# A change to a kernel

A Trainium2 kernel in Tile for eight cores. Each change is traced through the code before it is run; then its result is given, and at the end why.

## The reference

~~~python
import numpy as np
import jax
import jax.numpy as jnp
def _softmax(x, axis=-1):
    return jax.nn.softmax(x, axis=axis)
def _gelu(x):
    return jax.nn.gelu(x, approximate=True)
def _silu(x):
    return jax.nn.silu(x)
def _sigmoid(x):
    return jax.nn.sigmoid(x)
def _layernorm(x, axis=-1, eps=1e-05):
    m = jnp.mean(x, axis=axis, keepdims=True)
    v = jnp.var(x, axis=axis, keepdims=True)
    return (x - m) / jnp.sqrt(v + eps)
def _scatter_add(tgt, idx, src, axis=0):
    return tgt.at[idx].add(src)
def _segment_sum(src, seg, n):
    return jax.ops.segment_sum(src, seg, n)
kernel_name = 'mk_xattn_seq_d1_seqx_r8_24beea'
def setup_float32(seed: int=0):
    np.random.seed(seed)
    _w = jnp.asarray
    def _rec_inputs():
        import jax
        import jax.numpy as jnp
        _rk = jax.random.key(0)
        x = -0.000719 + 1.001 * jax.random.normal(jax.random.fold_in(_rk, 1), (4, 256, 160), jnp.float32)
        _lenS = 256 - jax.random.randint(jax.random.fold_in(_rk, 7), (4,), 0, max(1, 256 // 4) + 1, jnp.int32)
        _lenS2 = 1601 - jax.random.randint(jax.random.fold_in(_rk, 8), (4,), 0, max(1, 1601 // 4) + 1, jnp.int32)
        _ctx_2048P = jax.random.normal(jax.random.fold_in(_rk, 11), (4, 16, 256), jnp.float32)
        _ctx_2048c = jax.random.dirichlet(jax.random.fold_in(_rk, 511), 0.3 * jnp.ones((16,), jnp.float32), (4, 1601))
        _ctx_2048t = jnp.einsum('bsk,bkd->bsd', _ctx_2048c, _ctx_2048P)
        _ctx_2048t = _ctx_2048t * jax.lax.rsqrt(jnp.mean(jnp.square(_ctx_2048t)) + 1e-12) * 0.953939
        ctx_2048 = 0.00257118 + 0.99863 * (_ctx_2048t + 0.3 * jax.random.normal(jax.random.fold_in(_rk, 611), (4, 1601, 256), jnp.float32))
        fside_S_0 = jax.random.uniform(jax.random.fold_in(_rk, 12), (256,), jnp.float32, 0.0, 0.999706)
        return (x, ctx_2048, fside_S_0)
    x, ctx_2048, fside_S_0 = _rec_inputs()
    def _L0_xattn_setup():
        import jax, jax.numpy as jnp
        import numpy as np
        HEADS = 20
        NUM_TOKENS = 4
        IP_SCALE = 1.0
        SEM_SCALE = 0.5
        RESCALE = 1.0
        EPS = 1e-12
        def _l2norm(x, axis=-1):
            n = jnp.sqrt(jnp.sum(x * x, axis=axis, keepdims=True))
            return x / jnp.maximum(n, EPS)
        key = jax.random.key(0)
        ks = jax.random.split(key, 10)
        B, S, C = (2, 128, 160)
        T, E = (81, 256)
        inp = {'hidden_states': jax.random.normal(ks[0], (B, S, C), jnp.float32), 'encoder_hidden_states': jax.random.normal(ks[1], (B, T, E), jnp.float32), 'spatial_mask': jax.random.uniform(ks[2], (S,), jnp.float32), 'W_q': jax.random.normal(ks[3], (C, C), jnp.float32) * C ** (-0.5), 'W_k': jax.random.normal(ks[4], (E, C), jnp.float32) * E ** (-0.5), 'W_v': jax.random.normal(ks[5], (E, C), jnp.float32) * E ** (-0.5), 'W_k_ip': jax.random.normal(ks[6], (E, C), jnp.float32) * E ** (-0.5), 'W_v_ip': jax.random.normal(ks[7], (E, C), jnp.float32) * E ** (-0.5), 'W_out': jax.random.normal(ks[8], (C, C), jnp.float32) * C ** (-0.5), 'b_out': jnp.zeros((C,), jnp.float32)}
        return inp
    _L0_xattn_all = _L0_xattn_setup()
    _L0_xattn_in = {k: v for k, v in _L0_xattn_all.items() if k in ('W_q', 'W_k', 'W_v', 'W_k_ip', 'W_v_ip', 'W_out', 'b_out')}
    del _L0_xattn_all
    return {'x': x, 'ctx_2048': ctx_2048, 'fside_S_0': fside_S_0, 'L0_xattn_W_q': _L0_xattn_in['W_q'], 'L0_xattn_W_k': _L0_xattn_in['W_k'], 'L0_xattn_W_v': _L0_xattn_in['W_v'], 'L0_xattn_W_k_ip': _L0_xattn_in['W_k_ip'], 'L0_xattn_W_v_ip': _L0_xattn_in['W_v_ip'], 'L0_xattn_W_out': _L0_xattn_in['W_out'], 'L0_xattn_b_out': _L0_xattn_in['b_out']}
def reference_float32(x, ctx_2048, fside_S_0, L0_xattn_W_q, L0_xattn_W_k, L0_xattn_W_v, L0_xattn_W_k_ip, L0_xattn_W_v_ip, L0_xattn_W_out, L0_xattn_b_out):
    import jax
    import jax.numpy as jnp
    def _L0_xattn_ref(hidden_states, encoder_hidden_states, spatial_mask, W_q, W_k, W_v, W_k_ip, W_v_ip, W_out, b_out):
        import jax, jax.numpy as jnp
        import numpy as np
        HEADS = 20
        NUM_TOKENS = 4
        IP_SCALE = 1.0
        SEM_SCALE = 0.5
        RESCALE = 1.0
        EPS = 1e-12
        def _l2norm(x, axis=-1):
            n = jnp.sqrt(jnp.sum(x * x, axis=axis, keepdims=True))
            return x / jnp.maximum(n, EPS)
        B, S, C = hidden_states.shape
        H = HEADS
        Dh = C // H
        attn_scale = Dh ** (-0.5)
        residual = hidden_states
        text_ehs = encoder_hidden_states[:, :-NUM_TOKENS]
        ip_ehs = encoder_hidden_states[:, -NUM_TOKENS:]
        def heads(x):
            return x.reshape(B, -1, H, Dh).transpose(0, 2, 1, 3)
        q = heads(hidden_states @ W_q)
        k_t = heads(text_ehs @ W_k)
        v_t = heads(text_ehs @ W_v)
        scores_t = jnp.einsum('bhsd,bhtd->bhst', q, k_t) * attn_scale
        probs_t = jax.nn.softmax(scores_t, axis=-1)
        text_out = jnp.einsum('bhst,bhtd->bhsd', probs_t, v_t)
        text_out = text_out.transpose(0, 2, 1, 3).reshape(B, S, C)
        k_ip = heads(ip_ehs @ W_k_ip)
        v_ip = heads(ip_ehs @ W_v_ip)
        attn_scores = jnp.einsum('bhsd,bhnd->bhsn', q, k_ip) * attn_scale
        qsem = jnp.einsum('bhst,bte->bhse', probs_t, text_ehs)
        qsem = _l2norm(qsem)
        ip_n = _l2norm(ip_ehs)
        sem = jnp.einsum('bhse,bne->bhsn', qsem, ip_n)
        sem = jax.lax.stop_gradient(sem)
        fused = attn_scores + SEM_SCALE * sem
        probs_ip = jax.nn.softmax(fused, axis=-1)
        probs_ip = probs_ip * spatial_mask[None, None, :, None]
        ip_out = jnp.einsum('bhsn,bhnd->bhsd', probs_ip, v_ip)
        ip_out = ip_out.transpose(0, 2, 1, 3).reshape(B, S, C)
        out = text_out + IP_SCALE * ip_out
        out = out @ W_out + b_out
        out = out + residual
        return out / RESCALE
    x = _L0_xattn_ref(x, ctx_2048, fside_S_0, L0_xattn_W_q, L0_xattn_W_k, L0_xattn_W_v, L0_xattn_W_k_ip, L0_xattn_W_v_ip, L0_xattn_W_out, L0_xattn_b_out)
    return x
_drawn_inputs = setup_float32
def setup_float32(seed=0):
    import zlib
    import numpy as np
    out = dict(_drawn_inputs(seed))
    spreads = {'L0_xattn_b_out': (0.0, 0.1)}
    factors = {}
    for name, (base, spread) in spreads.items():
        noise = np.random.default_rng([zlib.crc32(name.encode()), seed]).standard_normal(out[name].shape)
        drawn = base * np.exp(spread * noise) if base else spread * noise
        out[name] = jnp.asarray(drawn.astype(out[name].dtype))
    for name, factor in factors.items():
        out[name] = (out[name] * factor).astype(out[name].dtype)
    return out
def setup_inputs():
    return {k: jnp.asarray(v).astype(jnp.bfloat16) for k, v in setup_float32(0).items()}
def reference(**inputs):
    out = reference_float32(**{k: v.astype(jnp.float32) for k, v in inputs.items()})
    return jax.tree.map(lambda v: v.astype(jnp.bfloat16), out)
~~~

## The kernel

This version passes the check below. Parts that the changes do not touch are left out, as marked.

~~~python
import numpy as np
import concourse.bass as bass
import concourse.tile as tile
from concourse import mybir
from concourse.libnrt import PhysicalAddress, get_dma_mask_from_physical, logical_to_physical_core_id
BF = mybir.dt.bfloat16
F32 = mybir.dt.float32
AF = mybir.ActivationFunctionType
OP = mybir.AluOpType
AX = mybir.AxisListType
NG, NJ = 5, 3
NQ = 3
W = 280
UW = 269
SCALE = 8.0 ** -0.5
LN_SCALE = float(2.0 ** 20)
PRE = "fffff a f a a f a f a f a 2 aaa 2 a 2 a 2 3 a 2 aaa 3 3"
POST = ("2 3 3", "3 2", "2 3 3")
LIMIT = 60.0
def input_shard_spec():
    b = ("core_a", "core_b")
    return {"x": (b, None, None), "ctx_2048": (b, None, None),
            "L0_xattn_W_q": (None, "hbm"), "L0_xattn_W_k": (None, "hbm"), "L0_xattn_W_v": (None, "hbm"),
            "L0_xattn_W_k_ip": (None, "hbm"), "L0_xattn_W_v_ip": (None, "hbm"), "L0_xattn_W_out": ("hbm", None)}
def kernel(tc, ins, outs):
    nc = tc.nc
    out = outs[0]
    x, ctx, fs = ins["x"], ins["ctx_2048"], ins["fside_S_0"]
    wq, wk, wv = ins["L0_xattn_W_q"], ins["L0_xattn_W_k"], ins["L0_xattn_W_v"]
    wki, wvi = ins["L0_xattn_W_k_ip"], ins["L0_xattn_W_v_ip"]
    wo, bo = ins["L0_xattn_W_out"], ins["L0_xattn_b_out"]
    from contextlib import ExitStack
    with ExitStack() as es:
        sb = es.enter_context(tc.tile_pool(name="sb", bufs=1))
        wk_pool = es.enter_context(tc.tile_pool(name="wkp", bufs=2))
        ps = es.enter_context(tc.tile_pool(name="ps", bufs=1, space=bass.MemoryType.PSUM))
        vcopy, acopy, pcopy = nc.vector.tensor_copy, nc.scalar.copy, nc.gpsimd.tensor_copy
        def bank(shape, dt=F32, name="bk", tag="ub"):
            return ps.tile(shape, dt, name=name, tag=tag, bufs=2)
        EC = [sb.tile([128, 12, W], BF, name=f"EC{c}") for c in range(2)]
        main = ctx[0, 0:1536, :].rearrange("(p c) e -> p c e", c=12)
        eye = sb.tile([128, 128], BF, name="eye")
        m16 = sb.tile([128, 4, 4], F32, name="m16")
        maskt = sb.tile([128, 4], F32, name="maskt")
        MK = sb.tile([128, 4, 128], BF, name="MK")
        xt = sb.tile([128, 2, 160], BF, name="xt")
        WQ = sb.tile([80, 176], BF, name="WQ")
        WK = sb.tile([128, 176], BF, name="WK")
        WVI = sb.tile([128, 2, 84], BF, name="WVI")
        WKI = sb.tile([128, 176], BF, name="WKI")
        WVP = sb.tile([128, 2, 80], BF, name="WVP")
        WOT = sb.tile([80, 160], BF, name="WOT")
        WW = sb.tile([121, 160], BF, name="WW")
        m80 = sb.tile([80, 10], F32, name="m80")
        eyeh = sb.tile([128, 128], BF, name="eyeh")
        fsb = sb.tile([128, 2], BF, name="fsb")
        tl = sb.tile([65, 256], BF, name="tl")
        ET5 = sb.tile([128, 5, W], BF, name="ET5")
        warm = sb.tile([128, 512], BF, name="warm")
        ones = sb.tile([128, 128], BF, name="ones")
        ET_ = mybir.EngineType
# ... lines 62 to 64 left out
        nc.vector.memset(warm[:], 0.0)
        nc.vector.memset(eye[:], 1.0)
        nc.vector.memset(m16[:], 1.0)
        nc.gpsimd.affine_select(eye[:], eye[:], [[-1, 128]], OP.is_equal, 0.0, base=0, channel_multiplier=1)
        nc.gpsimd.affine_select(m16[:], m16[:], [[-8, 4], [-32, 4]], OP.is_ge, 0.0, base=0, channel_multiplier=1)
        nc.gpsimd.affine_select(m16[:], m16[:], [[8, 4], [32, 4]], OP.is_ge, 0.0, base=7, channel_multiplier=-1)
        nc.vector.tensor_reduce(maskt[:], m16[:], AX.X, OP.add)
        vcopy(MK[:], maskt[:].unsqueeze(2).to_broadcast([128, 4, 128]))
        nc.sync.dma_start(out=xt[:], in_=x[0, :, :].rearrange("(i b k) c -> k i b c", b=2, k=2))
        nc.scalar.dma_start(out=EC[0][:, 0:4, 8:264], in_=main[:, 0:4, :])
        nc.gpsimd.dma_start(out=tl[:], in_=ctx[0, 1536:1601, :])
# ... lines 76 to 80 left out
        for j in range(2):
            nc.sync.dma_start(out=ET5[64 * j:64 * j + 64, :, 8:264],
                              in_=ctx[0, 1536:1600, :].unsqueeze(1).to_broadcast([64, 5, 256]))
        nc.sync.dma_start(out=EC[1][:, :, 8:264], in_=main[:, :, :])
        for k in range(2):
            nc.sync.dma_start(out=fsb[64 * k:64 * k + 64], in_=fs[:].rearrange("(i b k) -> k i b", b=2, k=2)[k])
        nc.sync.dma_start(out=WW[120:121, :], in_=bo[:].rearrange("(a c) -> a c", a=1))
        nc.sync.dma_start(out=WKI[:, 0:160], in_=wki[:, :].rearrange("(p a) c -> p (a c)", a=2))
        nc.sync.dma_start(out=WVP[:], in_=wvi[:, :].rearrange("(p a) c -> p a c", a=2))
        nc.sync.dma_start(out=WOT[:], in_=wo[:, :])
        nc.sync.dma_start(out=WW[40:120, :], in_=wo[:, :])
        nc.vector.memset(WQ[:, 160:176], 0.0)
        nc.vector.memset(WK[:, 160:176], 0.0)
# ... lines 94 to 98 left out
        nc.gpsimd.memset(m80[:], 1.0)
        nc.gpsimd.affine_select(m80[:], m80[:], [[-8, 10]], OP.is_ge, 0.0, base=0, channel_multiplier=1)
        nc.gpsimd.affine_select(m80[:], m80[:], [[8, 10]], OP.is_ge, 0.0, base=7, channel_multiplier=-1)
        nc.gpsimd.tensor_scalar(eyeh[:], eye[:], 0.5, None, OP.mult)
        lnb = sb.tile([128, 2], F32, name="lnb")
        nc.gpsimd.memset(lnb[:, 0:1], 1e-30)
        nc.gpsimd.memset(lnb[:, 1:2], float(0.5 * np.log(LN_SCALE)))
        def rsqrt(ap):
            nc.scalar.activation(ap, ap, AF.Ln, scale=LN_SCALE, bias=lnb[:, 0:1])
            nc.scalar.activation(ap, ap, AF.Exp, scale=-0.5, bias=lnb[:, 1:2])
        wps = bank([128, 512], F32, "wps", "ua")
        def warmup(k, n):
            for _ in range(k):
                nc.tensor.matmul(wps[:, 0:n], warm[:, 0:128], warm[:, 0:n], start=True, stop=True)
        xT = sb.tile([80, 2, 256], BF, name="xT")
        QR = sb.tile([128, NQ, 256], BF, name="QR")
        QB = [sb.tile([128, 4, 128], BF, name=f"QB_{g}") for g in range(NG)]
        ETs = [sb.tile([128, 2, 4, 128], BF, name=f"ET_{s}") for s in range(NJ)]
        KG = sb.tile([128, NQ, NJ, 128], BF, name="KG")
        VT = sb.tile([128, 12, 84], BF, name="VT")
        def qquads(lo, hi, q_ps, copy=vcopy):
            for q in range(lo, hi):
                for a in range(2):
                    for r in range(4):
                        nc.tensor.matmul(q_ps[32 * r:32 * r + 32, q - lo, :], WQ[:, 80 * a + 32 * q:80 * a + 32 * q + 32],
                                         xT[:, a, :], start=(a == 0), stop=(a == 1), tile_position=(0, 32 * r),
                                         skip_group_check=True)
            return lambda: copy(QR[:, lo:hi, :], q_ps)
        def qmask(g):
            q, m = g // 2, 2 * (g % 2)
            for j in range(2):
                nc.vector.tensor_scalar(QB[g][:].rearrange("p (b j) s -> p b j s", b=2)[:, :, j],
                                        QR[:, q, :].rearrange("p (b s) -> p b s", b=2), maskt[:, m + j:m + j + 1], None, OP.mult)
        def transposes(s, tps, engs, halves=(0, 1)):
            for eh in halves:
                for c in range(4):
                    nc.tensor.transpose(tps[eh][:, c, :], EC[0][:, 4 * s + c, 8:264].rearrange("p (e a) -> p a e", a=2)[:, eh, :], eye[:])
            for eh in halves:
                if engs[eh]:
                    engs[eh](ETs[s][:, eh], tps[eh])
        def kproj(s, q0, q1, copy, tag):
            kp = bank([128, q1 - q0, 128], F32, "kp", tag)
            for q in range(q0, q1):
                for eh in range(2):
                    for r in range(4):
                        nc.tensor.matmul(kp[32 * r:32 * r + 32, q - q0, :], WK[:, 80 * eh + 32 * q:80 * eh + 32 * q + 32],
                                         ETs[s][:, eh, r, :], start=(eh == 0), stop=(eh == 1),
                                         tile_position=(0, 32 * r), skip_group_check=True)
            return lambda: copy(KG[:, q0:q1, s, :], kp[:])
        def slots(e, c0, c1):
            ap = EC[e][:, c0:c1, :]
            return bass.AP(tensor=ap.tensor, offset=ap.offset, ap=[ap.ap[0], [W, c1 - c0], [UW, 2], [1, 8]])
        def vproj(c0, tag):
            vp = bank([128, 2, 84], F32, "vp", tag)
            for i in range(2):
                c = c0 + i
                for eh in range(2):
                    nc.tensor.matmul(vp[:, i, :], ETs[c // 4][:, eh, c % 4, :], WVI[:, eh, :],
                                     start=(eh == 0), stop=(eh == 1))
            def evac():
                vcopy(VT[:, c0:c0 + 2, :], vp[:])
                fill_v(0, c0, c0 + 2)
                fill_ip(0, c0, c0 + 2)
            return evac
        def fill_v(g, c0=0, c1=12):
            pcopy(slots(g % 2, c0, c1), VT[:, c0:c1, 16 * g:16 * g + 16].rearrange("p c (k d) -> p c k d", k=2))
        def fill_ip(c, c0=0, c1=12):
            pcopy(EC[c][:, c0:c1, 265:269], VT[:, c0:c1, 80:84])
        PT, PTT, UB = {}, {}, {}
        def scores(g, s):
            sc = ps.tile([128, 4, 512], F32, name="sc", tag="sc", bufs=1)
            for r in range(4):
                nc.tensor.matmul(sc[:, r, :], KG[32 * r:32 * r + 32, g // 2, s, :],
                                 QB[g][32 * r:32 * r + 32].rearrange("p h s -> p (h s)"),
                                 start=True, stop=True, tile_position=(32 * r, 0))
            pt = wk_pool.tile([128, 4, 4, 128], BF, name="pt", tag="pt", bufs=7)
            nc.scalar.activation(pt[:].rearrange("p r h s -> p r (h s)"), sc[:], AF.Exp, scale=SCALE)
            PT[g, s] = pt
        def ubank(g, j):
            if (g, j) in UB:
                return UB[g, j], False
            UB[g, j] = bank([128, 512], F32, f"ub{j}", "ua" if j < 2 else "ub")
            return UB[g, j], True
        def umain(g, s, heads, stop=False):
            for j in heads:
                ub, first = ubank(g, j)
                e = EC[g % 2]
                o = 0 if j % 2 == 0 else 8
                for c in range(4):
                    nc.tensor.matmul(ub[:, 0:UW], PT[g, s][:, c, j, :], e[:, 4 * s + c, o:o + UW],
                                     start=(first and c == 0), stop=(stop and c == 3))
        def utail(g, heads, stops=()):
            first = {u: ubank(g, u)[1] for u in heads}
            for u in heads:
                j, bk = u % 2, u // 2
                nc.tensor.matmul(UB[g, u][:, 0:UW], PTT["t"][64 * j:64 * j + 61, g, 128 * bk:128 * bk + 128],
                                 ET5[64 * j:64 * j + 61, g, 8 * j:8 * j + UW],
                                 start=first[u], stop=u in stops, tile_position=(64 * j, 0))
# ... lines 197 to 210 left out
        ETT = sb.tile([128, 2, 65], BF, name="ETT")
# ... lines 212 to 231 left out
        def tails():
            sc = ps.tile([128, 4, 512], F32, name="sc", tag="sc", bufs=1)
            for g in range(NG):
                r, m = g % 4, 2 * (g % 2)
                nc.tensor.matmul(sc[:, r, 256 * (g // 4):256 * (g // 4) + 256],
                                 KTB[32 * r:32 * r + 32, g // 2, m:m + 2].rearrange("p j t -> p (j t)"),
                                 QR[32 * r:32 * r + 32, g // 2, :],
                                 start=True, stop=True, tile_position=(32 * r, 0))
            ptt = sb.tile([128, NG, 256], BF, name="ptt")
            nc.scalar.activation(ptt[:, 0:4], sc[:, :, 0:256], AF.Exp, scale=SCALE)
            nc.scalar.activation(ptt[:, 4], sc[:, 0, 256:512], AF.Exp, scale=SCALE)
            PTT["t"] = ptt
        KTS = sb.tile([128, NQ, 64], BF, name="KTS")
        KTB = sb.tile([128, NQ, 4, 64], BF, name="KTB")
        VTT = sb.tile([128, 80], BF, name="VTT")
# ... lines 247 to 275 left out
        KB = sb.tile([32, NQ, 4, 4], BF, name="KB")
        VB = sb.tile([80, 10, 4], BF, name="VB")
        SIP = sb.tile([128, 2, 12, 4], F32, name="SIP")
        Y = sb.tile([128, 2, 121], BF, name="Y")
        ipn = sb.tile([128, 4], F32, name="ipn")
        ipm = sb.tile([128, 4], F32, name="ipm")
        SIN = sb.tile([128, 2, 2, 4], F32, name="SIN")
        sq = sb.tile([128, 2, 4], BF, name="sq")
        nc.gpsimd.memset(Y[:, :, 120:121], 0.5)
        nc.gpsimd.tensor_tensor(sq[:], ETT[:, :, 61:65], ETT[:, :, 61:65], OP.mult)
        fsf = sb.tile([128, 2], F32, name="fsf")
# ... lines 287 to 307 left out
        def ip_setup2():
            (b,) = ipb
            sip = b[:, 64:160]
            for bk in range(2):
                for q in range(NQ):
                    nc.tensor.matmul(sip[:, 48 * bk + 16 * q:48 * bk + 16 * q + 16], QR[0:32, q, 128 * bk:128 * bk + 128],
                                     KB[:, q].rearrange("p j n -> p (j n)"), start=True, stop=True, skip_group_check=True)
            nc.vector.tensor_scalar(SIP[:].rearrange("p b h n -> p (b h n)"), sip, SCALE, None, OP.mult)
        def vo_setup():
            b = bank([128, 512], F32, "vo")
            nc.tensor.matmul(b[0:40, 0:160], VB[:].rearrange("p h n -> p (h n)"), WOT[:], start=True, stop=True)
            vcopy(WW[0:40, :], b[0:40, 0:160])
        kmx = sb.tile([128, NQ], F32, name="kmx")
        ktm = sb.tile([128, NQ], F32, name="ktm")
        qmx = sb.tile([128, NQ], F32, name="qmx")
        zz = sb.tile([128, NQ, 16], BF, name="zz")
        flag = sb.tile([1, 1], mybir.dt.int32, name="flag")
        def kbound(q):
            nc.vector.tensor_reduce(kmx[:, q:q + 1], KG[:, q].rearrange("p s t -> p (s t)"), AX.X, OP.max,
                                    apply_absolute_value=True)
        def qbound():
            nc.vector.tensor_reduce(ktm[:], KTS[:], AX.X, OP.max, apply_absolute_value=True)
            nc.vector.tensor_reduce(qmx[:], QR[:], AX.X, OP.max, apply_absolute_value=True)
        def bound():
            nc.vector.tensor_tensor(kmx[:], kmx[:], ktm[:], OP.max)
            nc.vector.tensor_tensor(kmx[:], kmx[:], qmx[:], OP.mult)
            nc.vector.tensor_tensor(zz[:], kmx[:].unsqueeze(2).to_broadcast([128, NQ, 16]),
                                    m16[:].rearrange("p j r -> p (j r)").unsqueeze(1).to_broadcast([128, NQ, 16]), OP.mult)
        def bound2():
            bd = bank([1, 40], F32, "bd", "ub")
            nc.tensor.matmul(bd[:], ones[:, 0:1], zz[:].rearrange("p q n -> p (q n)")[:, 0:40], start=True, stop=True)
            bm = sb.tile([1, 1], F32, name="bm")
            nc.vector.tensor_reduce(bm[:], bd[:], AX.X, OP.max)
            nc.vector.tensor_scalar(flag[:], bm[:], 4.0 * LIMIT / SCALE, None, OP.is_gt)
        US = {}
        def ucopy(g, pr):
            if pr == 0:
                US[g] = wk_pool.tile([128, 2, 1064], F32, name="us", tag="us", bufs=2)
            for j in (2 * pr, 2 * pr + 1):
                b = (j % 2) * UW
                vcopy(US[g][:, pr, b:b + UW], UB[g, j][:, 0:UW])
        def phase(*gens):
            gens = list(gens)
            while gens:
                for z in list(gens):
                    if next(z, 1):
                        gens.remove(z)
        def finalize(g, split=False):
# ... lines 356 to 360 left out
            rz = wk_pool.tile([128, 2, 2], F32, name="rz", tag="rz")
            nsq = wk_pool.tile([128, 2, 2], F32, name="nsq", tag="nsq")
            f = wk_pool.tile([128, 2, 2], F32, name="f", tag="f")
            fu = wk_pool.tile([128, 4, 4], F32, name="fu", tag="fu")
            mx = wk_pool.tile([128, 4], F32, name="mx", tag="mx")
            zi = wk_pool.tile([128, 4], F32, name="zi", tag="zi")
            f4 = fu[:].rearrange("p (a b) n -> p a b n", a=2)
            z4 = zi[:].rearrange("p (a b) -> p a b", a=2)
            if not split:
                nc.vector.reciprocal(rz[:], zv)
                yield 0
            for u in range(4):
                a, b = u // 2, u % 2
                if split and b == 0:
                    nc.vector.reciprocal(rz[:, a], zv[:, a])
                    yield 0
                junk = wk_pool.tile([128, 256], BF, name="junk", tag="junk", bufs=4)
                e0 = 8 if b == 0 else UW
                ev = us[:, a, e0:e0 + 256]
                if split and u == 2:
                    nc.scalar.activation(junk[:], ev, AF.Square, scale=rz[:, a, b:b + 1], accum_out=f[:, a, b:b + 1])
                else:
                    nc.vector.scalar_tensor_tensor(junk[:], ev, rz[:, a, b:b + 1], ev, OP.mult, OP.mult,
                                                   accum_out=nsq[:, a, b:b + 1])
                    yield int(split and u == 1)
            for lo, hi in ((0, 2), (3, 4)) if split else ((0, 4),):
                fl, nl, rl = (t[:].rearrange("p a b -> p (a b)")[:, lo:hi] for t in (f, nsq, rz))
                nc.vector.tensor_tensor(fl, nl, rl, OP.mult)
                yield 0
            nc.vector.tensor_tensor(Y[:, :, 40 + 16 * g:56 + 16 * g].rearrange("p a (b d) -> p a b d", b=2), vv,
                                    rz[:].unsqueeze(3).to_broadcast([128, 2, 2, 8]), OP.mult)
            yield 0
            nc.vector.tensor_tensor(f4, ipv, ipn[:].unsqueeze(1).unsqueeze(1).to_broadcast([128, 2, 2, 4]), OP.mult)
            yield 1
            rsqrt(f[:])
            nc.vector.scalar_tensor_tensor(f[:], f[:], 1e12, rz[:], OP.min, OP.mult)
            yield 0
            nc.vector.tensor_tensor(f4, f4, f[:].unsqueeze(3).to_broadcast([128, 2, 2, 4]), OP.mult)
            yield 0
            nc.vector.tensor_tensor(f4, f4, SIP[:, :, 2 * g:2 * g + 2], OP.add)
            yield 0
            nc.vector.tensor_reduce(mx[:], fu[:], AX.X, OP.max)
            yield 0
            nc.vector.tensor_tensor(fu[:], fu[:], mx[:].unsqueeze(2).to_broadcast([128, 4, 4]), OP.subtract)
            if split:
                nc.scalar.activation(fu[:], fu[:], AF.Exp)
            yield 1
            if not split:
                nc.scalar.activation(fu[:], fu[:], AF.Exp)
            nc.vector.tensor_reduce(zi[:], fu[:], AX.X, OP.add)
            yield 0
            nc.vector.reciprocal(zi[:], zi[:])
            yield 0
            nc.vector.tensor_tensor(z4, z4, fsf[:].unsqueeze(2).to_broadcast([128, 2, 2]), OP.mult)
            yield 0
            nc.vector.tensor_tensor(Y[:, :, 8 * g:8 * g + 8].rearrange("p a (b n) -> p a b n", b=2), f4,
                                    z4.unsqueeze(3).to_broadcast([128, 2, 2, 4]), OP.mult)
            yield 1
        def small():
            return [wk_pool.tile([128, n], F32, name=nm, tag=nm, bufs=5) for nm, n in (("st", 8), ("wl", 4), ("ful", 4))]
        def finalize_last(g, u, tiles):
            st, w, fu = tiles
            bk, h = u // 2, 2 * g + u % 2
            nsq, rz, nm, zi = (st[:, i:i + 1] for i in range(4))
            ub = UB[g, u]
            e0, zc, vc = (8, 264, 0) if u % 2 == 0 else (0, 256, 261)
            vs = ub[:, vc:vc + 8]
            junk = wk_pool.tile([128, 256], BF, name="junkl", tag="junkl", bufs=2)
            nc.vector.reciprocal(rz, ub[:, zc:zc + 1])
            nc.scalar.activation(junk[:], ub[:, e0:e0 + 256], AF.Square, scale=rz, accum_out=nsq)
            rsqrt(nsq)
            yield 0
            nc.vector.scalar_tensor_tensor(w[:], ub[:, zc + 1:zc + 5], rz, ipm[:], OP.mult, OP.mult)
            yield 0
            nc.vector.tensor_scalar(Y[:, bk, 40 + 8 * h:48 + 8 * h], vs, rz, None, OP.mult)
            yield 1
            nc.vector.scalar_tensor_tensor(w[:], nsq.to_broadcast([128, 4]), 1e12, w[:], OP.min, OP.mult)
            yield 0
            yield 0
            nc.vector.tensor_tensor_reduce(fu[:], w[:], SIN[:, bk, u % 2, :], 1.0, 3e38, OP.add, OP.min, nm)
            nc.scalar.activation(fu[:], fu[:], AF.Exp, scale=-1.0, bias=nm, accum_out=zi)
            yield 1
            nc.vector.reciprocal(zi, zi)
            yield 0
            nc.vector.tensor_scalar(Y[:, bk, 4 * h:4 * h + 4], fu[:], zi, fsf[:, bk:bk + 1], OP.mult, OP.mult)
            yield 1
        def finalize_pair(g):
            rz, nsq, f, mx = (wk_pool.tile([128, 2], F32, name=nm, tag=nm) for nm in ("prz", "pnq", "pf", "pmx"))
            fu = wk_pool.tile([128, 2, 4], F32, name="pfu", tag="pfu")
            for u, (e0, zc) in enumerate(((8, 264), (0, 256))):
                junk = wk_pool.tile([128, 256], BF, name="junkl", tag="junkl", bufs=2)
                nc.vector.reciprocal(rz[:, u:u + 1], UB[g, u][:, zc:zc + 1])
                nc.scalar.activation(junk[:], UB[g, u][:, e0:e0 + 256], AF.Square, scale=rz[:, u:u + 1],
                                     accum_out=nsq[:, u:u + 1])
                if u:
                    rsqrt(nsq[:])
                yield 0
            for u, zc in enumerate((264, 256)):
                nc.vector.scalar_tensor_tensor(fu[:, u], UB[g, u][:, zc + 1:zc + 5], rz[:, u:u + 1], ipn[:], OP.mult, OP.mult)
                yield 0
            for u, vc in enumerate((0, 261)):
                h = 2 * g + u
                nc.vector.tensor_scalar(Y[:, 0, 40 + 8 * h:48 + 8 * h], UB[g, u][:, vc:vc + 8], rz[:, u:u + 1], None, OP.mult)
                yield 0
            b24 = [128, 2, 4]
            nc.vector.tensor_scalar(f[:], nsq[:], 1e12, None, OP.min)
            yield 0
            nc.vector.tensor_tensor(fu[:], fu[:], f[:].unsqueeze(2).to_broadcast(b24), OP.mult)
            yield 0
            nc.vector.tensor_tensor(fu[:], fu[:], SIP[:, 0, 2 * g:2 * g + 2], OP.add)
            yield 0
            nc.vector.tensor_reduce(mx[:], fu[:], AX.X, OP.max)
            yield 0
            nc.vector.tensor_tensor(fu[:], fu[:], mx[:].unsqueeze(2).to_broadcast(b24), OP.subtract)
            nc.scalar.activation(fu[:], fu[:], AF.Exp)
            yield 0
            nc.vector.tensor_reduce(mx[:], fu[:], AX.X, OP.add)
            yield 0
            nc.vector.reciprocal(mx[:], mx[:])
            yield 0
            nc.vector.tensor_scalar(mx[:], mx[:], fsf[:, 0:1], None, OP.mult)
            yield 0
            nc.vector.tensor_tensor(Y[:, 0, 8 * g:8 * g + 8].rearrange("p (b n) -> p b n", b=2), fu[:],
                                    mx[:].unsqueeze(2).to_broadcast(b24), OP.mult)
            yield 1
        A, B = (0, 1), (2, 3)
        every = [sb.tile([128, 2, 2, 320], BF, name=f"every{b}") for b in range(2)]
        total = [sb.tile([128, 2, 320], BF, name=f"total{b}") for b in range(2)]
        mine = [sb.tile([64, 2, 160], BF, name=f"mine{b}") for b in range(2)]
        umain(0, 0, B)
        scores(1, 0)
        utail(0, A, A)
        ucopy(0, 0)
        kbound(0)
        kbound(1)
        umain(0, 1, B)
        umain(0, 2, (2,))
# ... lines 498 to 503 left out
        place = {1: {"0A1": (1, 2), "0B1": (2, 0), "2A0": (2, 1)},
                 2: {"0A0": (2, 2), "0B0": (3, 0), "1B1": (3, 1), "2B1": (3, 2)},
                 3: {"1A1": (4, 0), "1B0": (4, 1), "2B0": (4, 2)}}
        fz = None
        for g in range(1, NG - 1):
            def block(j, units, stop=False):
                for u in units:
                    umain(g, j, (u,), stop)
                    at = place[g].get(f"{j}{'AABB'[u]}{u % 2}")
                    if at:
                        scores(*at)
# ... lines 515 to 520 left out
            if g == 1:
                rsqrt(ipn[:])
            if g > 1:
                phase(fz)
# ... lines 525 to 535 left out
            if g == 2:
                nc.gpsimd.tensor_scalar(ipm[:], ipn[:], -1.0, None, OP.mult)
                nc.gpsimd.tensor_scalar(SIN[:], SIP[:, :, 8:10], -1.0, None, OP.mult)
                for e in every:
                    nc.gpsimd.memset(e[:], 0.0)
# ... lines 541 to 544 left out
            block(1, B)
            block(2, A, True)
            ucopy(g, 0)
            if g == NG - 2:
                new = finalize(g, True)
                phase(fz, new)
            block(2, B, True)
            ucopy(g, 1)
            if g + 2 < NG:
# ... lines 554 to 559 left out
        umain(g, 1, A)
        utail(g, A + B)
        umain(g, 2, A, True)
        for s in range(NJ):
            umain(g, s, (2,), s == 2)
        for s in range(NJ):
            umain(g, s, (3,), s == 2)
        gens = dict(f=fz, a=finalize_pair(g), **{str(u): finalize_last(g, u, tiles[u]) for u in (2, 3)})
        def steps(seq):
            for ch in seq.replace(" ", ""):
                next(gens[ch])
        phase(fz, old)
        steps(PRE)
        big = nc.values_load(flag[0:1, 0:1], min_val=0, max_val=1)
        with tc.If(big > 0, preferred_fallthrough_block=True):
            KGF = sb.tile([128, 20, 448], BF, name="KGF")
            QBF = sb.tile([128, 20, 128], BF, name="QBF")
            VTF = sb.tile([128, 13, 2, 80], BF, name="VTF")
            qi = sb.tile([128, 128], BF, name="qi")
            ki = sb.tile([128, 448], BF, name="ki")
            P = sb.tile([128, 4, 384], BF, name="P")
            Pt = sb.tile([128, 64], BF, name="Pt")
            PF = sb.tile([128, 13, 128], BF, name="PF")
            rzf = sb.tile([128, 20], F32, name="rzf")
            nf = sb.tile([128, 20], F32, name="nf")
            mf = sb.tile([128, 20], F32, name="mf")
            wf = sb.tile([128, 20, 4], F32, name="wf")
            vf = sb.tile([128, 20, 8], F32, name="vf")
            kf = KGF[:].rearrange("p (b h) t -> p b h t", b=2)
            for q in range(NQ):
                n = min(4, 10 - 4 * q)
                for out_, in_ in ((kf[:, :, 4 * q:4 * q + n, 0:384], KG[:, q].rearrange("p s t -> p (s t)")),
                                  (kf[:, :, 4 * q:4 * q + n, 384:448], KTS[:, q, :])):
                    vcopy(out_, in_.unsqueeze(1).unsqueeze(1).to_broadcast([128, 2, n, in_.shape[-1]]))
            for g in range(NG):
                vcopy(QBF[:].rearrange("p (b h) t -> p b h t", b=2)[:, :, 2 * g:2 * g + 2],
                      QB[g][:].rearrange("p (b j) t -> p b j t", b=2))
            vcopy(VTF[:, 0:12], VT[:, :, 0:80].unsqueeze(2).to_broadcast([128, 12, 2, 80]))
            vcopy(VTF[:, 12], VTT[:].unsqueeze(1).to_broadcast([128, 2, 80]))
            nc.vector.memset(Pt[:], 0.0)
            with tc.For_i(0, 20, 1) as i:
# ... lines 601 to 604 left out
                sc = ps.tile([128, 4, 512], F32, name="scf", tag="sc", bufs=1)
                for r in range(4):
                    nc.tensor.matmul(sc[:, r, 0:445], qi[32 * r:32 * r + 32], ki[32 * r:32 * r + 32, 0:445],
                                     start=True, stop=True, tile_position=(32 * r, 0))
                nm = wk_pool.tile([128, 1], F32, name="nmf", tag="nmf")
                nc.vector.tensor_reduce(nm[:], sc[:, :, 0:445], AX.XY, OP.max, negate=True)
                nc.vector.tensor_scalar(nm[:], nm[:], SCALE, None, OP.mult)
                nc.scalar.activation(P[:], sc[:, :, 0:384], AF.Exp, scale=SCALE, bias=nm[:])
                nc.scalar.activation(Pt[:, 0:61], sc[:, 0, 384:445], AF.Exp, scale=SCALE, bias=nm[:])
                pp = ps.tile([128, 4, 1024], BF, name="pp", tag="sc", bufs=1)
                for c in range(12):
                    nc.tensor.transpose(pp[:, c // 4, 128 * (c % 4):128 * (c % 4) + 128],
                                        P[:, c % 4, 128 * (c // 4):128 * (c // 4) + 128], eye[:])
                nc.tensor.transpose(pp[0:64, 3, 0:128], Pt[:], eye[:])
                acopy(PF[:, 0:12, :].rearrange("p (b c) s -> p b (c s)", b=3), pp[:, 0:3, 0:512])
                acopy(PF[0:64, 12, :], pp[0:64, 3, 0:128])
                ue = bank([128, 512], F32, "ue", "ua")
                for c in range(13):
                    n = 128 if c < 12 else 61
                    nc.tensor.matmul(ue[:, 0:UW], PF[0:n, c, :], EC[0][:, c, 0:UW] if c < 12 else ET5[0:n, 0, 0:UW],
                                     start=(c == 0), stop=(c == 12))
                rz = wk_pool.tile([128, 1], F32, name="rzi", tag="rzi")
                nq = wk_pool.tile([128, 1], F32, name="nqi", tag="nqi")
                junk = wk_pool.tile([128, 256], BF, name="junkl", tag="junkl", bufs=2)
                nc.vector.reciprocal(rz[:], ue[:, 264:265])
                nc.scalar.activation(junk[:], ue[:, 8:264], AF.Square, scale=rz[:], accum_out=nq[:])
                vcopy(rzf[:, bass.ds(i, 1)], rz[:])
                vcopy(nf[:, bass.ds(i, 1)], nq[:])
                nc.vector.scalar_tensor_tensor(wf[:].rearrange("p i n -> p (i n)")[:, bass.ds(i * 4, 4)], ue[:, 265:269],
                                               rz[:], ipn[:], OP.mult, OP.mult)
                nc.vector.tensor_scalar(vf[:].rearrange("p i d -> p (i d)")[:, bass.ds(i * 8, 8)], ue[:, 0:8],
                                        rz[:], None, OP.mult)
            rsqrt(nf[:])
            nc.vector.tensor_scalar(nf[:], nf[:], 1e12, None, OP.min)
            vcopy(tiles[3][0][:, 0:1], nf[:, 19:20])
            nc.vector.tensor_scalar(tiles[3][1][:], wf[:, 19], -1.0, None, OP.mult)
            b20 = [128, 20, 4]
            nc.vector.tensor_tensor(wf[:], wf[:], nf[:].unsqueeze(2).to_broadcast(b20), OP.mult)
            nc.vector.tensor_scalar(tiles[2][1][:], wf[:, 18], -1.0, None, OP.mult)
            nc.vector.tensor_tensor(wf[:].rearrange("p (b h) n -> p b h n", b=2), wf[:].rearrange("p (b h) n -> p b h n", b=2),
                                    SIP[:, :, 0:10], OP.add)
            nc.vector.tensor_reduce(mf[:], wf[:], AX.X, OP.max)
            nc.vector.tensor_tensor(wf[:], wf[:], mf[:].unsqueeze(2).to_broadcast(b20), OP.subtract)
            nc.scalar.activation(wf[:], wf[:], AF.Exp)
            nc.vector.tensor_reduce(mf[:], wf[:], AX.X, OP.add)
            nc.vector.reciprocal(mf[:], mf[:])
            for bk in range(2):
                h = slice(10 * bk, 10 * bk + 10)
                nc.vector.tensor_scalar(mf[:, h], mf[:, h], fsf[:, bk:bk + 1], None, OP.mult)
                nc.vector.tensor_tensor(Y[:, bk, 0:40].rearrange("p (h n) -> p h n", n=4), wf[:, h],
                                        mf[:, h].unsqueeze(2).to_broadcast([128, 10, 4]), OP.mult)
                vcopy(Y[:, bk, 40:120].rearrange("p (h d) -> p h d", d=8), vf[:, h])
        yT = sb.tile([121, 2, 128], BF, name="yT")
        fin = ps.tile([128, 4, 512], F32, name="fin", tag="sc", bufs=1)
        yT_ps = [fin[0:121, 3, 0:64].bitcast(BF), bank([121, 128], BF, "yt", "ua")[:]]
        o_ps = [[fin[0:64, 1 + k, 0:160] for k in range(2)], [bank([64, 160], F32, "o10", "ua")[:], fin[0:64, 0, 0:160]]]
        def base(bk):
            for k in range(2):
                nc.tensor.matmul(o_ps[bk][k], eyeh[:, 64 * k:64 * k + 64], xt[:, bk, :], start=True, stop=False)
        def project(bk):
            for k in range(2):
                nc.tensor.matmul(o_ps[bk][k], yT[:, bk, 64 * k:64 * k + 64], WW[:], start=False, stop=True)
        base(0)
        base(1)
        steps(POST[0])
        nc.tensor.transpose(yT_ps[0], Y[:, 0, :], eye[:])
        steps(POST[1])
        vcopy(yT[:, 0, :], yT_ps[0])
        project(0)
        steps(POST[2])
        nc.tensor.transpose(yT_ps[1], Y[:, 1, :], eye[:])
        vcopy(yT[:, 1, :], yT_ps[1])
        for k in range(2):
            acopy(mine[0][:, k, :], o_ps[0][k])
        project(1)
        for k in range(2):
            (vcopy, acopy)[k](mine[1][:, k, :], o_ps[1][k])
        with tc.collective(replica_groups=[list(range(8))], shared_outs=[e[:] for e in every], sems=2) as cc:
            for bk in range(2):
                for arm in tc.SwitchCoreId([ET_.Pool]):
                    def core(r):
                        return logical_to_physical_core_id(arm.logical - arm.logical % 8 + r, arm.node_id_4, trn_type="TRN2")
                    rank, root = arm.logical % 8, core(0)
                    pa = PhysicalAddress.from_phys(root, node_id=arm.node_id_4)
                    p0 = 64 * (rank // 2 % 2)
                    cc.remote_dma(every[bk][p0:p0 + 64, rank // 4, rank % 2, :], mine[bk][:].rearrange("p k o -> p (k o)"),
                                  remote_sem=cc.sems[bk], pid=pa.pnc, routing_id=pa.rid,
                                  dma_engine_mask=get_dma_mask_from_physical(arm.pa.phys, root))
                    if rank == 0:
                        cc.wait_inc(cc.sems[bk], sum(bin(get_dma_mask_from_physical(core(r), root)).count("1")
                                                     for r in range(8)), acquire=[every[bk][:]])
        for bk in range(2):
            for hb in range(2):
                nc.vector.tensor_tensor(total[bk][:, hb, :], every[bk][:, hb, 0, :], every[bk][:, hb, 1, :], OP.add)
                (nc.sync, nc.scalar)[hb].dma_start(
                    out=out[2 * hb:2 * hb + 2, :, :].rearrange("b (i t k) o -> t (b i) (k o)", t=2, k=2)[bk],
                    in_=total[bk][:, hb, :])
        order.close()
~~~

## The check

Each version is built for the chip and then run in the instruction-level simulator with its race detector on. The run must end, and the outputs must be finite and agree with the reference within bounds. A version can fail by a data race, a semaphore race, a deadlock, NaN or inf, wrong values, a read of memory that it has not written, or a refusal by the build. The simulator fills memory that was never written with NaN and refuses most reads of bytes that still belong to an earlier tile. Tile gives a tile its slot at its first write; tiles of one tag take their slots in the order in which the code first writes them, while other ready work may be reordered; a deadlock over slots is found when the kernel is built.

## Change 1, to the kernel above

~~~diff
--- before.py
+++ after.py
@@ -14,8 +14,8 @@
 UW = 269
 SCALE = 8.0 ** -0.5
 LN_SCALE = float(2.0 ** 20)
-PRE = "fffff a f a a f a f a f a 2 aaa 2 a 2 a 2 3 a 2 aaa 3 3"
-POST = ("2 3 3", "3 2", "2 3 3")
+PRE = ("fffff a f aa f a f a f a 2 aaaa 2 2 3 aaa 2", "2 33")
+POST = ("2 3 3", "2 2 3 3")
 LIMIT = 60.0
 def input_shard_spec():
     b = ("core_a", "core_b")
@@ -445,7 +445,8 @@
             nc.vector.tensor_scalar(Y[:, bk, 4 * h:4 * h + 4], fu[:], zi, fsf[:, bk:bk + 1], OP.mult, OP.mult)
             yield 1
         def finalize_pair(g):
-            rz, nsq, f, mx = (wk_pool.tile([128, 2], F32, name=nm, tag=nm) for nm in ("prz", "pnq", "pf", "pmx"))
+            rz, nsq, nm, zi = (wk_pool.tile([128, 2], F32, name=nm, tag=nm) for nm in ("prz", "pnq", "pnm", "pzi"))
+            w = wk_pool.tile([128, 2, 4], F32, name="pw", tag="pw")
             fu = wk_pool.tile([128, 2, 4], F32, name="pfu", tag="pfu")
             for u, (e0, zc) in enumerate(((8, 264), (0, 256))):
                 junk = wk_pool.tile([128, 256], BF, name="junkl", tag="junkl", bufs=2)
@@ -456,33 +457,25 @@
                     rsqrt(nsq[:])
                 yield 0
             for u, zc in enumerate((264, 256)):
-                nc.vector.scalar_tensor_tensor(fu[:, u], UB[g, u][:, zc + 1:zc + 5], rz[:, u:u + 1], ipn[:], OP.mult, OP.mult)
+                nc.vector.scalar_tensor_tensor(w[:, u], UB[g, u][:, zc + 1:zc + 5], rz[:, u:u + 1], ipm[:], OP.mult, OP.mult)
                 yield 0
             for u, vc in enumerate((0, 261)):
                 h = 2 * g + u
                 nc.vector.tensor_scalar(Y[:, 0, 40 + 8 * h:48 + 8 * h], UB[g, u][:, vc:vc + 8], rz[:, u:u + 1], None, OP.mult)
                 yield 0
-            b24 = [128, 2, 4]
-            nc.vector.tensor_scalar(f[:], nsq[:], 1e12, None, OP.min)
-            yield 0
-            nc.vector.tensor_tensor(fu[:], fu[:], f[:].unsqueeze(2).to_broadcast(b24), OP.mult)
-            yield 0
-            nc.vector.tensor_tensor(fu[:], fu[:], SIP[:, 0, 2 * g:2 * g + 2], OP.add)
-            yield 0
-            nc.vector.tensor_reduce(mx[:], fu[:], AX.X, OP.max)
-            yield 0
-            nc.vector.tensor_tensor(fu[:], fu[:], mx[:].unsqueeze(2).to_broadcast(b24), OP.subtract)
-            nc.scalar.activation(fu[:], fu[:], AF.Exp)
-            yield 0
-            nc.vector.tensor_reduce(mx[:], fu[:], AX.X, OP.add)
-            yield 0
-            nc.vector.reciprocal(mx[:], mx[:])
-            yield 0
-            nc.vector.tensor_scalar(mx[:], mx[:], fsf[:, 0:1], None, OP.mult)
-            yield 0
-            nc.vector.tensor_tensor(Y[:, 0, 8 * g:8 * g + 8].rearrange("p (b n) -> p b n", b=2), fu[:],
-                                    mx[:].unsqueeze(2).to_broadcast(b24), OP.mult)
-            yield 1
+            for u in range(2):
+                nc.vector.scalar_tensor_tensor(w[:, u], nsq[:, u:u + 1].to_broadcast([128, 4]), 1e12, w[:, u], OP.min, OP.mult)
+                yield 0
+            for u in range(2):
+                nc.vector.tensor_tensor_reduce(fu[:, u], w[:, u], SIN[:, 0, u, :], 1.0, 3e38, OP.add, OP.min, nm[:, u:u + 1])
+                nc.scalar.activation(fu[:, u], fu[:, u], AF.Exp, scale=-1.0, bias=nm[:, u:u + 1], accum_out=zi[:, u:u + 1])
+                yield 0
+            nc.vector.reciprocal(zi[:], zi[:])
+            yield 0
+            for u in range(2):
+                h = 2 * g + u
+                nc.vector.tensor_scalar(Y[:, 0, 4 * h:4 * h + 4], fu[:, u], zi[:, u:u + 1], fsf[:, 0:1], OP.mult, OP.mult)
+                yield 0
         A, B = (0, 1), (2, 3)
         every = [sb.tile([128, 2, 2, 320], BF, name=f"every{b}") for b in range(2)]
         total = [sb.tile([128, 2, 320], BF, name=f"total{b}") for b in range(2)]
@@ -569,7 +562,21 @@
             for ch in seq.replace(" ", ""):
                 next(gens[ch])
         phase(fz, old)
-        steps(PRE)
+        steps(PRE[0])
+        yT = sb.tile([121, 2, 128], BF, name="yT")
+        yT0 = bank([121, 128], BF, "yt0", "ua")
+        o0 = bank([64, 2, 160], F32, "o0", "ua")
+        def block0():
+            nc.tensor.transpose(yT0[:], Y[:, 0, :], eye[:])
+            for k in range(2):
+                nc.tensor.matmul(o0[:, k, :], eyeh[:, 64 * k:64 * k + 64], xt[:, 0, :], start=True, stop=False,
+                                 skip_group_check=True)
+            acopy(yT[:, 0, :], yT0[:])
+            for k in range(2):
+                nc.tensor.matmul(o0[:, k, :], yT[:, 0, 64 * k:64 * k + 64], WW[:], start=False, stop=True,
+                                 skip_group_check=True)
+        steps(PRE[1])
+        block0()
         big = nc.values_load(flag[0:1, 0:1], min_val=0, max_val=1)
         with tc.If(big > 0, preferred_fallthrough_block=True):
             KGF = sb.tile([128, 20, 448], BF, name="KGF")
@@ -618,7 +625,7 @@
                 nc.tensor.transpose(pp[0:64, 3, 0:128], Pt[:], eye[:])
                 acopy(PF[:, 0:12, :].rearrange("p (b c) s -> p b (c s)", b=3), pp[:, 0:3, 0:512])
                 acopy(PF[0:64, 12, :], pp[0:64, 3, 0:128])
-                ue = bank([128, 512], F32, "ue", "ua")
+                ue = bank([128, 512], F32, "ue", "ub")
                 for c in range(13):
                     n = 128 if c < 12 else 61
                     nc.tensor.matmul(ue[:, 0:UW], PF[0:n, c, :], EC[0][:, c, 0:UW] if c < 12 else ET5[0:n, 0, 0:UW],
@@ -654,31 +661,21 @@
                 nc.vector.tensor_tensor(Y[:, bk, 0:40].rearrange("p (h n) -> p h n", n=4), wf[:, h],
                                         mf[:, h].unsqueeze(2).to_broadcast([128, 10, 4]), OP.mult)
                 vcopy(Y[:, bk, 40:120].rearrange("p (h d) -> p h d", d=8), vf[:, h])
-        yT = sb.tile([121, 2, 128], BF, name="yT")
+            block0()
         fin = ps.tile([128, 4, 512], F32, name="fin", tag="sc", bufs=1)
-        yT_ps = [fin[0:121, 3, 0:64].bitcast(BF), bank([121, 128], BF, "yt", "ua")[:]]
-        o_ps = [[fin[0:64, 1 + k, 0:160] for k in range(2)], [bank([64, 160], F32, "o10", "ua")[:], fin[0:64, 0, 0:160]]]
-        def base(bk):
-            for k in range(2):
-                nc.tensor.matmul(o_ps[bk][k], eyeh[:, 64 * k:64 * k + 64], xt[:, bk, :], start=True, stop=False)
-        def project(bk):
-            for k in range(2):
-                nc.tensor.matmul(o_ps[bk][k], yT[:, bk, 64 * k:64 * k + 64], WW[:], start=False, stop=True)
-        base(0)
-        base(1)
+        yT1 = bank([121, 128], BF, "yt1", "ub")
+        o1 = [fin[0:64, k, 0:160] for k in range(2)]
+        for k in range(2):
+            nc.tensor.matmul(o1[k], eyeh[:, 64 * k:64 * k + 64], xt[:, 1, :], start=True, stop=False)
         steps(POST[0])
-        nc.tensor.transpose(yT_ps[0], Y[:, 0, :], eye[:])
+        acopy(mine[0][:], o0[:])
         steps(POST[1])
-        vcopy(yT[:, 0, :], yT_ps[0])
-        project(0)
-        steps(POST[2])
-        nc.tensor.transpose(yT_ps[1], Y[:, 1, :], eye[:])
-        vcopy(yT[:, 1, :], yT_ps[1])
+        nc.tensor.transpose(yT1[:], Y[:, 1, :], eye[:])
+        vcopy(yT[:, 1, :], yT1[:])
         for k in range(2):
-            acopy(mine[0][:, k, :], o_ps[0][k])
-        project(1)
+            nc.tensor.matmul(o1[k], yT[:, 1, 64 * k:64 * k + 64], WW[:], start=False, stop=True)
         for k in range(2):
-            (vcopy, acopy)[k](mine[1][:, k, :], o_ps[1][k])
+            (vcopy, acopy)[k](mine[1][:, k, :], o1[k])
         with tc.collective(replica_groups=[list(range(8))], shared_outs=[e[:] for e in every], sems=2) as cc:
             for bk in range(2):
                 for arm in tc.SwitchCoreId([ET_.Pool]):
~~~

### Trace

1. The diff, in order.
- `PRE` becomes a pair and `POST` a pair. They count the `next` calls on `f`, `a`, `2`, `3`.
- `finalize_pair` gets new tiles `pnm`, `pzi`, `pw`. It reads `ipm` and `SIN[:, 0, u, :]` and writes `Y[:, 0, ...]`.
- `yT`, `yT0` and `o0` are made before the `If`. `yT0` and `o0` are PSUM tiles of tag `ua`, and `block0` does block 0's transpose and projection.
- Inside the `If`, `ue` moves from `ua` to `ub`, and `block0()` is called again after `Y` is rebuilt.
- After the `If`, `yT1` is in `ub`, `o1` is in `fin` banks 0 and 1, `mine[0]` is copied from `o0` in one instruction, and the `POST` steps are shorter.

2. `f` count. Old `PRE`: `fffff` plus four single `f` is 9. New: `fffff`, `f`, `f`, `f`, `f`, again 9. The `f` generator receives the same calls, so the left-out lines of `finalize` do not matter here.

3. `a` count. The new `finalize_pair` yields 2 (Square loop), 2 (`w`), 2 (`Y` values), 2 (min), 2 (reduce and Exp), 1 (reciprocal) and 2 (final `Y`), which is 13. New `PRE[0]` has 1+2+1+1+1+4+3 = 13 `a`. The old generator yields 15 times against 15 calls, which confirms the counting method. `Y[:, 0, 32:40]` is complete before `block0`.

4. Count for `2`. `finalize_last` yields: (1) reciprocal, Square and rsqrt; (2) `w`; (3) `Y` values; (4) min; (5) an empty one; (6) reduce and Exp; (7) `reciprocal(zi, zi)`; (8) `Y[:, bk, 4 * h:4 * h + 4]`. The final write therefore needs eight calls. New calls on `2`: `PRE[0]` has four, `PRE[1]` one, `POST[0]` one and `POST[1]` two, total 8. Head 8 is complete.

5. Count for `3`. Old: three in `PRE`, then 2, 1 and 2 in `POST`, total 8. New: one in `PRE[0]` (`2 2 3 aaa 2`), two in `PRE[1]` (`2 33`), two in `POST[0]` (`2 3 3`) and two in `POST[1]` (`2 2 3 3`), total 7. The seventh call stops after `nc.vector.reciprocal(zi, zi)`. The eighth, which holds the write to `Y`, is never made.

6. Does anything else write those bytes? For `u` = 3, `bk` = 1 and `h` = 9, so the missing write is `Y[:, 1, 36:40]`. Printed writers of `Y`: the memset touches only column 120. `finalize(g)` for g up to 3 writes columns 8g to 8g+7, at most 31, plus 40+16g upwards, at most 103. `finalize_pair` writes only `Y[:, 0]`. `finalize_last` for head 8 writes 32:36. The branch writes 0:40, but only when `big > 0`, the overflow path. `flag` is set above a score bound of 60, and ordinary normal inputs with 8-wide heads stay well below it, so the branch is presumably skipped. `Y` comes from `sb`, with `bufs=1` and its own name. Some lines are left out; no printed line fills columns 36:40.

7. Who reads them? `nc.tensor.transpose(yT1[:], Y[:, 1, :], eye[:])` reads all 121 columns. Columns 36 to 39 hold the NaN fill. The projection contracts over those rows, so NaN there would make every value of `o1` NaN, and then `mine[1]`. This holds on every schedule.

8. New groups in `o0`. The tile is `[64, 2, 160]` fp32, 1280 bytes per partition, hence one bank, with both `k` on quadrants 0 and 1. Issue order: residual k=0 with `start=True`, residual k=1 with `start=True`, then projection k=0 and k=1 with `start=False`. Does the second start disturb the first group? The Trainium skill's page "PSUM — Partial Sum Buffer" says a first-matmul flag clears the written bits of the whole bank over the quadrants written, data left in place. So after residual k=1, the bits of columns 0:160 are clear. Projection k=0 then overwrites instead of adding, and the half-residual `eyeh` term is lost for k=0. `skip_group_check=True` silences the group check. The k=1 half accumulates correctly. Across the cores that sum, half of block 0's rows lack the residual of unit size, far beyond rounding. This is a second, certain fault, finite in value.

9. `fin`: `o1[0]` and `o1[1]` use banks 0 and 1 of a four-bank tile, one group per bank, so the starts do not meet. This pair closes.

10. PSUM slots. `ua` has two slots, held by `UB[4, 0]` and `UB[4, 1]`. `finalize_pair` finishes reading both by its sixth step, before `yT0` and `o0` are first written. In `ub`, `UB[4, 2]` and `UB[4, 3]` are last read in step 3 of `finalize_last`. `2` has had five calls and `3` has had three before the `If`, so `ue` finds a released slot. `o0` and `yT0` stay live across the branch in `ua`, which is why `ue` moved. `yT1` in `ub` then follows `ue` or the old tiles. No cycle of slots appears.

11. New operands in `finalize_pair`. `w[:, u]` is `[128, 4]` and `nsq[:, u:u + 1].to_broadcast([128, 4])` matches it, as does `SIN[:, 0, u, :]`. `SIN` is made at g == 2 from `SIP[:, :, 8:10]`, heads 8 and 9, which fit g = 4. The sign convention matches `finalize_last`: `ipm` is negated, the reduce is a min, and Exp has scale -1. SBUF growth is tens of bytes. `acopy(mine[0][:], o0[:])` reads `[64, 2, 160]` in one PSUM bank into the same shape.

12. Branch rewrite. `block0()` in the `If` restarts both groups with `start=True` and rewrites `yT[:, 0, :]`, after `Y` is rebuilt. This path is ordered by tile dependencies, though it repeats the fault of step 8.

13. Weighing. Two certain faults stand: the unwritten `Y[:, 1, 36:40]`, which puts NaN into block 1 at its transpose, and the lost residual in block 0, which only the final comparison would show. The NaN is met during the run, before any comparison. The bytes belong to no earlier tile, so they hold the fill value itself. The forecast is a failure by NaN, with the label of an unwritten read as the close alternative and wrong values behind it.

Verdict before the run: it produces NaN or inf (chance of passing: 2 in 100).

### Result

The version produced NaN or inf.

~~~text
concourse.bass_interp.WorkerFailure: Worker process crashed during simulation: 1 (exit code 1), 2 (exit code 1), 3 (exit code 1), 4 (exit code 1), 5 (exit code 1), 6 (exit code 1), 7 (exit code 1), 8 (exit code 1)
Worker 1 raised bass_rust.NonfiniteError: yt1_1239 has 512 nan elements, 3.3057851239669422%
(The other workers' errors are in this exception's `raised`, and on stderr.)
~~~

## Trying a fix

Step 5 found it: head 9 gets seven calls, so `Y[:, 1, 36:40]` stays fill. In worker 1's `yt1_1239`, 4 rows × 128 columns give 512 NaN, and 4/121 is 3.3058%. Here `POST[1]` supplies the eighth, and step 8's second start in `o0` goes too.

~~~diff
--- before.py
+++ after.py
@@ -16,5 +16,5 @@
 LN_SCALE = float(2.0 ** 20)
 PRE = ("fffff a f aa f a f a f a 2 aaaa 2 2 3 aaa 2", "2 33")
-POST = ("2 3 3", "2 2 3 3")
+POST = ("2 3 3", "2 2 3 3 3")
 LIMIT = 60.0
 def input_shard_spec():
@@ -570,5 +570,5 @@
             nc.tensor.transpose(yT0[:], Y[:, 0, :], eye[:])
             for k in range(2):
-                nc.tensor.matmul(o0[:, k, :], eyeh[:, 64 * k:64 * k + 64], xt[:, 0, :], start=True, stop=False,
+                nc.tensor.matmul(o0[:, k, :], eyeh[:, 64 * k:64 * k + 64], xt[:, 0, :], start=(k == 0), stop=False,
                                  skip_group_check=True)
             acopy(yT[:, 0, :], yT0[:])
~~~

Head 9 now reaches its eighth yield, so all 121 columns are written before the transpose. In `o0` the k=0 start clears the bank's bits; residual k=1 overwrites its clear columns, and both projections add. The call in the branch does the same again. No tile or slot is added. The risk is the order of the two residual matmuls, which rests on TensorE's queue order, and a fault hidden past the transpose. A pass is likely. Chance of passing: 86 in 100.

The patched version passed the check.

The patched version passed, so both edits together suffice on the simulated path; neither was run alone, and nothing was run on a chip. The branch's second `block0()` was likely not entered. The patch cures both faults and gives up no part of the change. Its second edit rests on TensorE's queue order: residual k=0 must clear the bank before k=1 writes.

## Why change 1 failed

For the missing write the deciding rule is in the code: a Python generator emits only what its `next` calls reach. Before the change the strings gave `3` all eight calls.

A chip would be harmed too: the instruction is missing from the program, so the projection would take whatever bytes lie in `Y` there instead of head 9's weights for this block.

The second fault, in `o0`, follows from the zero region of step 8: only the first matmul issued in a bank and quadrant may start while groups with disjoint columns are open together. A later group's first matmul finds its bits clear and overwrites without a start. Before the change no two residual groups shared a bank: three lay in separate banks of `fin` and one in `o10`.

The trace in hindsight. The forecast was right. Steps 4, 5 and 6 decided it: eight yields, seven calls on `3`, and no printed writer of `Y[:, 1, 36:40]` outside the branch but the write that was never reached. Recounting gives the same numbers, 9 for `f`, 13 for `a`, 8 for `2`.

Step 6 rested on left-out lines and on "presumably skipped" for the overflow branch. Worker 1's NaN elements settle both for that worker, since no left-out line had filled the columns and the branch would have written 0:40.

The second fault, in step 8, was never run by itself: the NaN stopped the failing version first, and the patched version mends both at once. The written-bits rule in the Trainium skill supports it.

To carry over. When a change rewrites strings that step generators by hand, count the calls per generator across all strings against its yields, and find which write lies before the last yield. When two accumulation groups share a PSUM bank and a 32-partition quadrant of it, check that no group's start falls between another's start and its last accumulate.
